# A change to a kernel

A Trainium2 kernel in raw Bass. Each change is traced through the code before it is run; then its result is given, and at the end why.

## The inputs

From the reference program:

~~~python
kernel_name = 'mk_macaron_d2_jaxref_r8_ef87c6'
~~~

The reference program's inputs, by name, type and shape:

~~~text
L0_attn_x: float32 [16, 256, 128]
L0_attn_qkv_weight: float32 [384, 128]
L0_attn_proj_weight: float32 [128, 128]
L0_attn_proj_bias: float32 [128]
L0_ffn_k0: bool [256, 512]
L0_ffn_k1: bool [512, 512]
L0_ffn_k2: bool [512, 128]
L0_ffn_s0: float32 []
L0_ffn_s1: float32 []
L0_ffn_s2: float32 []
L1_attn_past_states: float32 [2, 1, 256, 128]
L1_attn_Wq: float32 [128, 128]
L1_attn_bq: float32 [128]
L1_attn_Wk: float32 [128, 128]
L1_attn_bk: float32 [128]
L1_attn_Wv: float32 [128, 128]
L1_attn_bv: float32 [128]
L1_attn_Wo: float32 [128, 128]
L1_attn_bo: float32 [128]
L1_attn_Wrq: float32 [128, 128]
L1_attn_brq: float32 [128]
L1_attn_Wrk: float32 [128, 128]
L1_attn_brk: float32 [128]
L1_attn_Wrv: float32 [128, 128]
L1_attn_brv: float32 [128]
L1_attn_Wg: float32 [256, 128]
L1_attn_bg: float32 [128]
L1_ffn_Wr: float32 [128, 8]
L1_ffn_br: float32 [8]
L1_ffn_W1: float32 [8, 128, 512]
L1_ffn_b1: float32 [8, 512]
L1_ffn_W2: float32 [8, 512, 128]
L1_ffn_b2: float32 [8, 128]
~~~

## The kernel

This version passes the check below. Parts that the changes do not touch are left out, as marked.

~~~python
from contextlib import ExitStack
import concourse.bass as bass
from concourse import mybir
F32 = mybir.dt.float32
F32R = mybir.dt.float32r
U8 = mybir.dt.uint8
U32 = mybir.dt.uint32
ALU = mybir.AluOpType
ACT = mybir.ActivationFunctionType
AX = mybir.AxisListType
P = 128
BATCH, SEQ, C = 16, 256, 128
# ... lines 13 to 17 left out
HB = 4
LN_EPS = 1e-5
LIN_EPS = 1e-15
NE = 8
NH = 16
D = C // NH
NG = 4
PAST = 2
SCALE = float(1.0 / (D ** 0.5))
BT = SEQ // P
# ... lines 28 to 30 left out
def stats_vector(v, nc, b, s, layer):
# ... lines 32 to 37 left out
    nc.vector.tensor_tensor(diff, even[:, :, 1], odd[:, :, 1], ALU.subtract).then_inc(done, 1)
# ... lines 39 to 65 left out
FFN_XT, FFN_Y, FFN_YT = 4, 5, 6
def ffn_tensor(pe, nc, b, s):
    bank = b.banks
    def turn_x(c):
# ... lines 70 to 72 left out
        for j in range(CT):
            mm = pe.transpose(bank[:, FFN_XT, P * j:P * j + P], b.xn[:, j, :], b.ident[:, :])
        mm.then_inc(s["xt_full"], 1)
    def first(c):
# ... lines 77 to 83 left out
    def middle(c, m):
        for k in range(HB):
# ... lines 86 to 89 left out
            mm = pe.matmul(bank[:, m, :], w, b.h_lo[:, k, :], start=False, stop=k == HB - 1)
        mm.then_inc(s["z_full"], 1)
    def last(c):
        pe.wait_ge(s["y_copied"], c + 1)
        for k in range(HB):
            pe.wait_ge(s["z_split"], 8 * c + 5 + k)
            pe.matmul(bank[:, FFN_Y, :], b.k2[:, k, :], b.g_hi[:, k, :], start=k == 0, stop=False)
            mm = pe.matmul(bank[:, FFN_Y, :], b.k2[:, k, :], b.g_lo[:, k, :], start=False, stop=k == HB - 1)
        mm.then_inc(s["y_full"], 1)
    def turn_y(c):
        pe.wait_ge(s["y_copied"], c + 2)
        pe.wait_ge(s["x_added"], c + 1)
        for j in range(CT):
            mm = pe.transpose(bank[:, FFN_YT, P * j:P * j + P], b.y[:, P * j:P * j + P], b.ident[:, :])
        mm.then_inc(s["yt_full"], 1)
# ... lines 105 to 125 left out
def ffn_scalar(act, nc, b, s):
    bank = b.banks
    stats_scalar(act, nc, b, s)
    act.sem_inc(s["y_copied"], 1)
# ... lines 130 to 158 left out
def ffn_vector(v, nc, b, s, layer):
    bank = b.banks
    stats_vector(v, nc, b, s, layer)
    v.sem_inc(s["x_added"], 1)
# ... lines 163 to 168 left out
    def x_lo(c):
        v.wait_ge(s["x_hi"], c + 1)
        nc.vector.tensor_tensor(b.xl[:, :], bank[:, FFN_XT, :], b.xh[:, :].bitcast(F32),
                                ALU.subtract).then_inc(s["x_split"], 1)
    def relu_lo(n, m, hi, lo):
        v.wait_ge(s["z_hi"], n + 1)
        nc.vector.scalar_tensor_tensor(lo[:, m, :], bank[:, m, :], 0.0, hi[:, m, :].bitcast(F32),
                                       ALU.max, ALU.subtract).then_inc(s["z_split"], 1)
    def add(c):
        v.wait_ge(s["yt_full"], c + 1)
        xs = b.xc[:, bass.ds(c, 1), :]
        nc.vector.tensor_tensor(xs, xs, bank[:, FFN_YT:FFN_YT + 1, :], ALU.add).then_inc(s["x_added"], 1)
        v.wait_ge(s["x_added"], c + 2)
        for j in range(CT):
            nc.vector.bn_stats(b.bn[:, bass.ds(c * CT + j, 1), :], b.x[:, bass.ds(c * CT + j, 1), :]).then_inc(b.bn_done, 1)
# ... lines 184 to 209 left out
LIN_XT, LIN_Q, LIN_KV, LIN_SUM, LIN_NUM = 0, 1, 2, 4, 6
def lin_tensor(pe, nc, b, s):
    bank = b.banks
    with pe.Fori(0, NCH) as c:
        pe.wait_ge(s["xn_ready"], c + 1)
        pe.wait_ge(s["x_added"], c + 1)
        for j in range(CT):
            mm = pe.transpose(bank[:, LIN_XT, P * j:P * j + P], b.xn[:, j, :], b.ident[:, :])
        mm.then_inc(s["xt_full"], 1)
        pe.wait_ge(s["xt_ready"], c + 1)
        for half in range(2):
            for j in range(2):
                t = 2 * half + j
                mm = pe.matmul(bank[:, LIN_KV + half, 256 * j:256 * j + 256], b.xT[:, P * t:P * t + P],
                               b.wkv0[:, :], start=True, stop=True)
            mm.then_inc(s["kv_full"], 1)
        pe.matmul(bank[:, LIN_Q, :], b.wq0[:, :], b.xT[:, :], start=True, stop=True).then_inc(s["q_full"], 1)
        for e in range(2):
            pe.wait_ge(s["kv_ready"], 2 * c + e + 1)
            for j in range(2):
                t = 2 * e + j
                mm = pe.matmul(bank[:, LIN_SUM + e, 0:256], b.kv[:, t, 0:P], b.kv[:, t, P:3 * P],
                               start=j == 0, stop=j == 1)
            mm.then_inc(s["sum_full"], 1)
# ... lines 234 to 240 left out
        for e in range(2):
            pe.wait_ge(s["ratio_ready"], 2 * c + e + 1)
            for j in range(2):
# ... lines 244 to 246 left out
                mm = pe.matmul(bank[:, LIN_XT, P * t:P * t + P], b.ones[0:1, 0:P], b.pb0[0:1, :],
                               start=False, stop=True)
        mm.then_inc(s["y_full"], 1)
def lin_scalar(act, nc, b, s):
    bank = b.banks
# ... lines 252 to 262 left out
def lin_vector(v, nc, b, s, layer):
    bank = b.banks
    stats_vector(v, nc, b, s, layer)
    v.sem_inc(s["x_added"], 1)
# ... lines 267 to 269 left out
    def attend(c):
# ... lines 271 to 274 left out
        for e in range(2):
            v.wait_ge(s["ratio_full"], 2 * c + e + 1)
            sl = slice(SEQ * e, SEQ * e + SEQ)
            nc.vector.tensor_scalar(b.rec[:, sl], bank[:, LIN_NUM + e, SEQ:2 * SEQ], LIN_EPS, None, ALU.add).then_inc(s["den"], 1)
            v.wait_ge(s["den"], 2 * c + e + 1)
            nc.vector.reciprocal(b.rec[:, sl], b.rec[:, sl]).then_inc(s["inv"], 1)
# ... lines 281 to 283 left out
    def add(c):
        v.wait_ge(s["y_full"], c + 1)
        xs = b.xc[:, bass.ds(c, 1), :]
        nc.vector.tensor_tensor(xs, xs, bank[:, LIN_XT:LIN_XT + 1, :], ALU.add).then_inc(s["x_added"], 1)
        v.wait_ge(s["x_added"], c + 2)
        for j in range(CT):
            nc.vector.bn_stats(b.bn[:, bass.ds(c * CT + j, 1), :], b.x[:, bass.ds(c * CT + j, 1), :]).then_inc(b.bn_done, 1)
# ... lines 291 to 303 left out
MOE_XT, MOE_LG = 6, 7
MOE_Y, MOE_YT = (4, 6), (5, 7)
# ... lines 306 to 313 left out
def moe_gpsimd(pool, nc, b, s):
    w2 = b.w2_raw[:, :, :].rearrange("p k c -> p (k c)")
    def split(e, half, part):
# ... lines 317 to 320 left out
        else:
            pool.wait_ge(s["weights_hi"], 2 * e + part - 1)
            nc.gpsimd.tensor_tensor(w_lo, raw, w_hi.bitcast(F32), ALU.subtract).then_inc(s["weights_split"], 1)
    def hi(n):
        pool.wait_ge(s["z_gelu"], HB * n + HI_GPSIMD + 1 + HB)
        pool.wait_ge(s["h_used"], HB * n + HI_GPSIMD + 1)
        pool.sem_inc(s["passed"], 1)
        nc.gpsimd.tensor_copy(b.h_hi[:, HI_GPSIMD, :], b.h_raw[:, HI_GPSIMD, :]).then_inc(s["hi_gpsimd"], 1)
    def expert(e, half):
# ... lines 330 to 332 left out
        pool.sem_inc(s["passed"], 1)
# ... lines 334 to 338 left out
    pool.sem_inc(s["weights_split"], 2)
# ... lines 340 to 348 left out
def moe_tensor(pe, nc, b, s):
    bank = b.banks
    pe.sem_inc(s["h_used"], HB)
    pe.sem_inc(s["lg_full"], 1)
    pe.sem_inc(s["yt_full"], 1)
    with pe.Fori(0, NCH) as c:
        pe.wait_ge(s["xn_ready"], c + 1)
        pe.wait_ge(s["x_split"], c + 1)
        for j in range(CT):
            mm = pe.transpose(bank[:, MOE_XT, P * j:P * j + P], b.xn[:, j, :], b.ident[:, :])
        mm.then_inc(s["xt_full"], 1)
        pe.wait_ge(s["xt_ready"], c + 1)
        pe.wait_ge(s["lg_ready"], c + 1)
        for j in range(CT):
            mm = pe.matmul(bank[:, MOE_LG, NE * j:NE * j + NE], b.xT[:, P * j:P * j + P], b.wr[:, :],
                           start=True, stop=True)
        mm.then_inc(s["lg_full"], 1)
    def first(n, c, m, half):
# ... lines 367 to 381 left out
    def turn_y(n, parity):
        pe.wait_ge(s["y_copied"], n + 1 + 2)
        pe.wait_ge(s["x_added"], n + 1)
        for j in range(CT):
            mm = pe.transpose(bank[:, MOE_YT[parity], P * j:P * j + P], b.y[:, P * j:P * j + P], b.ident[:, :])
        mm.then_inc(s["yt_full"], 1)
    def step(e, c, parity, half, edge=None):
# ... lines 389 to 417 left out
def moe_scalar(act, nc, b, s):
    bank = b.banks
    stats_scalar(act, nc, b, s)
    act.sem_inc(s["z_gelu"], HB)
    act.sem_inc(s["y_copied"], 2)
# ... lines 423 to 429 left out
    def gelu(n, e, m):
        act.wait_ge(s["z_full"], HB * n + m + 1)
        act.wait_ge(s["h_split"], HB * n + m + 1)
        act.sem_inc(s["passed"], 1)
        nc.scalar.activation(b.h_raw[:, m, :], bank[:, m, :], ACT.Gelu,
                             bias=b.b1[:, bass.ds(4 * e + m, 1)]).then_inc(s["z_gelu"], 1)
    def hi(n, m):
        act.wait_ge(s["z_gelu"], HB * n + m + 1 + HB)
        act.wait_ge(s["h_used"], HB * n + m + 1)
        act.sem_inc(s["passed"], 1)
# ... lines 440 to 447 left out
    def y_copy(n, e, parity):
        act.wait_ge(s["h_used"], HB * n + HB + HB)
        act.wait_ge(s["yt_full"], n + 1)
        act.sem_inc(s["passed"], 1)
        nc.scalar.activation(b.y[:, :], bank[:, MOE_Y[parity], :], ACT.Identity,
                             bias=b.b2[:, bass.ds(e, 1)]).then_inc(s["y_copied"], 1)
    def expert(e, last=False):
# ... lines 455 to 468 left out
def moe_vector(v, nc, b, s, layer):
    bank = b.banks
    stats_vector(v, nc, b, s, layer)
    v.sem_inc(s["h_split"], HB)
    v.sem_inc(s["x_added"], 2)
    for name in ("x_split", "lg_ready"):
        v.sem_inc(s[name], 1)
# ... lines 476 to 480 left out
    def route(c):
        v.wait_ge(s["x_hi"], c + 1)
        nc.vector.tensor_tensor(b.xl_all[:, bass.ds(c * CH, CH)], bank[:, MOE_XT, :],
                                b.xh_all[:, bass.ds(c * CH, CH)].bitcast(F32), ALU.subtract).then_inc(s["x_split"], 1)
# ... lines 485 to 488 left out
        v.sem_inc(s["passed"], 1)
# ... lines 490 to 492 left out
        nc.vector.tensor_tensor(diff, b.top[:, :, 1], b.top[:, :, 0], ALU.subtract).then_inc(s["rt_diff"], 1)
# ... lines 494 to 525 left out
    def lo(n, m):
# ... lines 527 to 532 left out
        nc.vector.tensor_tensor(b.h_lo[:, m, :], b.h_raw[:, m, :], b.h_hi[:, m, :].bitcast(F32),
                                ALU.subtract).then_inc(s["h_split"], 1)
    def hi(n):
        v.wait_ge(s["z_gelu"], HB * n + HI_VECTOR + 1 + HB)
        v.wait_ge(s["h_used"], HB * n + HI_VECTOR + 1)
        v.sem_inc(s["passed"], 1)
        nc.vector.tensor_copy(b.h_hi[:, HI_VECTOR, :], b.h_raw[:, HI_VECTOR, :]).then_inc(s["hi_vector"], 1)
    def add(n, e, c, parity):
        v.wait_ge(s["yt_full"], n + 2)
        v.wait_ge(s["x_added"], n + 2)
        for j in range(CT):
            xs = b.x[:, bass.ds(c * CT + j, 1), :]
            ins = nc.vector.scalar_tensor_tensor(xs, bank[:, MOE_YT[parity]:MOE_YT[parity] + 1, P * j:P * j + P],
                                                 b.wfe[:, bass.ds(c * CT * NE + j * NE + e, 1)], xs,
                                                 ALU.mult, ALU.add)
        ins.then_inc(s["x_added"], 1)
    def step(n, e, c, parity):
# ... lines 550 to 572 left out
    step(n, NE - 2, NCH - 1, 1)
    step(n + 1, NE - 1, 0, 0)
    with v.Fori(0, NCH // 2 - 2) as i:
        step(n + 2 * i + 2, NE - 1, 2 * i + 1, 1)
        step(n + 2 * i + 3, NE - 1, 2 * i + 2, 0)
    step(n + NCH - 2, NE - 1, NCH - 3, 1)
    add(NE * NCH - 2, NE - 1, NCH - 2, 0)
    add(NE * NCH - 1, NE - 1, NCH - 1, 1)
    v.wait_ge(s["x_added"], NE * NCH + 2)
    with v.Fori(0, TILES) as t:
# ... lines 583 to 641 stand in the diff
            beside = side[g, (2 * n + u) % per_group]
            yield from beside[0:1]
            if n > 1:
# ... lines 645 to 662 stand in the diff
        self.n = {}
        self.mark = {}
    def add(self, key, k=1):
        self.n[key] = self.n.get(key, 0) + k
    def at(self, key):
# ... lines 668 to 685 stand in the diff
        pass
    elif kind in ("k", "q", "rq"):
        k.add("s")
        k.add("split")
        if kind == "k":
            k.add("masked")
    elif kind == "mix":
# ... lines 693 to 735 stand in the diff
    k = Counts()
    pe.sem_inc(s["pv_done"], P_SLOTS // 2)
    pe.sem_inc(s["flipped"], PV_SLOTS)
    pe.wait_ge(b.loaded["att"], 16 * b.n_loads["att"])
    pe.wait_ge(s["sel_ready"], 2)
    units = []
# ... lines 742 to 748 stand in the diff
        if uses_st:
            pe.wait_ge(s["st_free"], k.at("st") + 1)
            st = ST_BANK + 2 * k.slot("st", ST_SLOTS)
# ... lines 752 to 758 stand in the diff
                elif first:
                    pe.wait_ge(s["s_free"], k.mark["q", 0] + 1 + S_SLOTS)
                    pe.wait_ge(s["masked"], NG * k.at("prep") + NG + 1)
# ... lines 762 to 779 stand in the diff
            for n in range(4):
                h = 4 * g + 2 * (u % 2) + n // 2
                if kind == "own":
                    lhs, rhs = b.k_own[:, h, tiles[n % 2]], b.q_own[:, g, :]
                else:
                    at = SEQ * (u // 2) + P * (n % 2)
                    lhs, rhs = b.k_rec[:, h, at:at + P], b.q_rec[:, g, :]
                mm = pe.matmul(bank[:, st + n // 2, SEQ * (n % 2):SEQ * (n % 2) + SEQ], lhs, rhs,
                               start=True, stop=True)
# ... lines 789 to 806 stand in the diff
                mm = pe.transpose(bank[:, pv_bank, SEQ + P * j:SEQ + P * j + P],
                                  b.pvs[:, k.slot("flip", PV_SLOTS), tiles[j]], b.ident[:, :])
            mm.then_inc(s["flipped"], 1)
            k.mark["flip_" + kind] = k.at("flip")
        elif what == "past" and kind == "k":
            pe.matmul(out_s[0:QK, :], b.wrk[:, g, :], b.pastT[:, :], start=True, stop=True).then_inc(s["s_full"], 1)
        elif what == "past":
            for n in range(PAST * BT):
                out = bank[:, st, P * n:P * n + P]
                pe.matmul(out, b.pastT[:, P * n:P * n + P], b.wrv[:, :], start=True, stop=False)
# ... lines 817 to 823 stand in the diff
            w = {"k": b.wk, "q": b.wq, "rq": b.wrq}[kind]
            rhs = b.outT[:, :] if kind == "rq" else b.xT[:, 0:SEQ]
            pe.matmul(out_s[0:QK, 0:SEQ], w[:, g, :], rhs, start=True, stop=True).then_inc(s["s_full"], 1)
            k.mark[kind, g] = k.at("s")
        elif what == "prep" and kind == "x":
            pe.wait_ge(s["xn_ready"], k.at("prep") + 1)
            for j in range(BT):
                mm = pe.transpose(bank[:, st, tiles[j]], b.xn[:, j, :], b.ident[:, :])
            mm.then_inc(s["st_full"], 1)
            k.mark["xT"] = k.at("st")
        elif what == "prep" and kind == "v":
            for j in range(BT):
                mm = pe.matmul(bank[:, st, tiles[j]], b.xT[:, tiles[j]], b.wv[:, :], start=True, stop=True)
            mm.then_inc(s["st_full"], 1)
        elif what == "own" and kind == "ctx":
            pe.wait_ge(s["normed"], k.mark["flip_own"] + 1 + PV_SLOTS)
# ... lines 840 to 848 stand in the diff
            pe.wait_ge(s["normed"], k.mark["flip_start"] + PV_SLOTS)
            for j in range(BT):
                mm = pe.transpose(bank[:, st, tiles[j]], b.rctx[:, j, :], b.ident[:, :])
# ... lines 852 to 860 stand in the diff
            pe.transpose(out_s[:, 0:P], b.mixd[:, tiles[g]], b.ident[:, :]).then_inc(s["s_full"], 1)
    run_prologue(k, body)
    run_steps(pe, k, body)
def att_scalar(act, nc, b, s):
    bank = b.banks
    stats_scalar(act, nc, b, s)
# ... lines 867 to 873 stand in the diff
            act.wait_ge(s["pv_done"], k.at("save") + 1 + P_SLOTS // 2)
            act.wait_ge(s["flipped"], k.at("save") + 1)
            nc.scalar.copy(b.pvs[:, k.slot("save", PV_SLOTS), :], bank[:, pv_bank, 0:SEQ]).then_inc(s["pv_saved"], 1)
            return
        if kind in ("k", "q", "rq"):
            act.wait_ge(s["s_full"], k.at("s") + 1)
            width = PAST * SEQ if what == "past" else SEQ
            if what == "prep" and kind == "k":
                act.wait_ge(s["masked"], k.at("masked") - NG + 1)
            dst = {"k": b.k_parts, "q": b.q_own, "rq": b.q_rec}[kind]
            bias = b.brk if what == "past" else {"k": b.bk, "q": b.bq, "rq": b.brq}[kind]
            nc.scalar.activation(dst[0:QK, g, 0:width], bank[0:QK, S_BANK + k.slot("s", S_SLOTS), 0:width],
                                 ACT.Identity, bias=bias[0:QK, g:g + 1]).then_inc(s["s_hi"], 1)
            return
# ... lines 888 to 894 stand in the diff
            nc.scalar.activation(b.p[:, k.slot("unit", P_SLOTS), :].rearrange("p (a n) -> p a n", a=2),
                                 bank[:, st:st + 2, :], ACT.Exp, scale=SCALE).then_inc(s["st_free"], 1)
        elif what == "past":
            nc.scalar.copy(b.v_rec[:, :, :, 0:D],
                           bank[:, st, :].rearrange("p (n h d) -> p n h d", h=NH, d=D)).then_inc(s["st_free"], 1)
        elif kind == "v":
            nc.scalar.copy(b.v_own[:, :, :, 0:D],
                           bank[:, st, 0:SEQ].rearrange("p (n h d) -> p n h d", h=NH, d=D)).then_inc(s["st_free"], 1)
        elif kind == "x":
            nc.scalar.copy(b.xT[:, 0:SEQ], bank[:, st, 0:SEQ]).then_inc(s["st_free"], 1)
        elif what == "own" and kind == "ctx":
            nc.scalar.activation(b.ctxT[:, :], bank[:, st, 0:SEQ], ACT.Identity,
                                 bias=b.bv[:, 0:1]).then_inc(s["st_free"], 1)
        elif what == "fin" and kind == "ctx":
            nc.scalar.activation(b.rcT[:, :], bank[:, st, 0:SEQ], ACT.Identity,
                                 scale=1.0 / PAST).then_inc(s["st_free"], 1)
# ... lines 911 to 919 stand in the diff
    act.wait_ge(s["half_bg"], 1)
    run_prologue(k, body)
    run_steps(act, k, body)
def att_gpsimd(pool, nc, b, s):
    pool.wait_ge(b.loaded["att"], 16 * b.n_loads["att"])
# ... lines 925 to 935 stand in the diff
            for h in range(4):
                out = b.k_rec[0:QK, 4 * g + h, :] if what == "past" else b.k_own[0:QK, 4 * g + h, :]
                width = PAST * SEQ if what == "past" else SEQ
                ins = nc.gpsimd.tensor_scalar(out, b.k_parts[0:QK, g, 0:width].bitcast(F32), b.headmask[0:QK, h:h + 1],
                                              1.0, ALU.mult, ALU.mult)
            ins.then_inc(s["masked"], 1)
    run_prologue(k, body)
    run_steps(pool, k, body)
def att_vector(v, nc, b, s, layer):
    bank = b.banks
    stats_vector(v, nc, b, s, layer)
    v.sem_inc(s["s_free"], S_SLOTS)
    v.sem_inc(s["normed"], PV_SLOTS)
    v.wait_ge(b.loaded["att"], 16 * b.n_loads["att"])
    nc.vector.tensor_copy(b.k_rec[QK:P, :, :].rearrange("p h (a n) -> p (h a) n", a=PAST),
                          b.sel[QK:P, NH:NH + NH * PAST, None].to_broadcast([32, NH * PAST, SEQ])).then_inc(s["sel_ready"], 1)
    nc.vector.tensor_scalar(b.bg[:, :], b.bg[:, :], 0.5, None, ALU.mult).then_inc(s["half_bg"], 1)
    k = Counts()
    def xn(entry):
        for j in range(BT):
            ins = normalise(nc, b, b.xn[:, j, :], bass.ds(entry * BT + j, 1))
        ins.then_inc(s["xn_ready"], 1)
    xn(0)
    def body(what, kind, g, u, t, e):
# ... lines 960 to 976 stand in the diff
        elif kind in ("k", "q", "rq"):
            v.wait_ge(s["s_hi"], k.at("split") + 1)
            width = PAST * SEQ if what == "past" else SEQ
            dst = {"k": b.k_parts, "q": b.q_own, "rq": b.q_rec}[kind]
            bias = b.brk if what == "past" else {"k": b.bk, "q": b.bq, "rq": b.brq}[kind]
            rows = slice(32, 64) if kind == "k" else slice(64, 96)
            part = dst[rows, g, 0:width]
            nc.vector.scalar_tensor_tensor(part, src[rows, 0:width], bias[rows, g:g + 1], part.bitcast(F32),
                                           ALU.add, ALU.subtract).then_inc(s["s_free"], 1)
        elif what == "flip":
            n = k.at("flip")
# ... lines 988 to 993 left out
            ctx = b.ctx if kind == "own" else b.rctx
            out = ctx[:, :, 32 * g:32 * g + 32].rearrange("p j (h d) -> p j h d", d=D)
            inv = inv[:, :, :, None].to_broadcast([P, BT, 4, D])
            if kind == "own" or u == 0:
                nc.vector.tensor_tensor(out, acc[:, :, :, 0:D], inv, ALU.mult).then_inc(s["normed"], 1)
            else:
                nc.vector.tensor_tensor(b.rec_tmp[:, :, :, :], acc[:, :, :, 0:D], inv, ALU.mult).then_inc(s["scaled"], 1)
                v.wait_ge(s["scaled"], k.at("scaled") + 1)
                nc.vector.tensor_tensor(out, out, b.rec_tmp[:, :, :, :], ALU.add).then_inc(s["normed"], 1)
        elif what == "fin" and kind == "ctx":
# ... lines 1004 to 1022 stand in the diff
            nc.vector.bn_stats(b.bn[:, bass.ds(tile, 1), :], xs).then_inc(b.bn_done, 1)
    run_prologue(k, body)
    run_steps(v, k, body)
def macaron(nc, a, out):
    with ExitStack() as ctx:
        def sb(name, shape, dt=F32):
            return ctx.enter_context(nc.sbuf_tensor(name, shape, dt))
        def sems(prefix, names):
            return {n: ctx.enter_context(nc.semaphore(f"{prefix}_{n}")) for n in names}
# ... lines 1032 to 1063 left out
        b.wkv0 = sb("wkv0", [P, 2 * C])
        b.wp0 = sb("wp0", [P, C])
        b.pb0 = sb("pb0", [1, C])
        b.blockmask = sb("blockmask", [P, 2 * C])
# ... lines 1068 to 1071 left out
        b.rec, b.ratio, b.qT = (work[:, n * CH:(n + 1) * CH] for n in (4, 5, 6))
# ... lines 1073 to 1091 left out
        b.wg = sb("wg", [P, 2, C])
# ... lines 1093 to 1097 left out
        b.q_own, b.q_rec = (sb(n, [P, NG, SEQ], F32R) for n in ("q_own", "q_rec"))
        b.k_parts = sb("k_parts", [QK, NG, PAST * SEQ], F32R)
        b.m_own, b.m_rec = (sb(n, [P, BT, QK + P], F32R) for n in ("m_own", "m_rec"))
        b.mx_own = sb("mx_own", [P, BT, 4])
        b.mx_rec = sb("mx_rec", [P, BT, 8])
        b.p = work[:, :].rearrange("p (k n) -> p k n", k=P_SLOTS)
        b.v_own = sb("v_own", [P, BT, NH, VW])
        b.v_rec = sb("v_rec", [P, PAST * BT, NH, VW])
        b.pvs = sb("pvs", [P, 2, SEQ])
# ... lines 1107 to 1113 stand in the diff
            "ffn": [(b.k0u[:, :, :], a["L0_ffn_k0"].rearrange("(h p) n -> p h n", p=P)),
                    (b.k1u[:, :, :], a["L0_ffn_k1"].rearrange("(k p) n -> p k n", p=P)),
                    (b.k2u[:, :, :], a["L0_ffn_k2"].rearrange("(k p) n -> p k n", p=P)),
                    (b.sc[:, 0:3], a["s_cols"]), (b.ident[:, :], a["ident"])],
            "lin": [(b.wq0[:, :], a["wqkv0_t"][:, 0:C]), (b.wkv0[:, :], a["wqkv0_t"][:, C:3 * C]),
                    (b.wp0[:, :], a["wproj0_t"]), (b.pb0[:, :], a["L0_attn_proj_bias"].rearrange("(o f) -> o f", o=1)),
                    (b.blockmask[:, :], a["blockmask"])],
# ... lines 1121 to 1136 left out
        x_in = [ctx.enter_context(nc.semaphore(f"x_in{c}")) for c in range(NCH)]
        b.bn_done = ctx.enter_context(nc.semaphore("bn_done"))
        x_out = ctx.enter_context(nc.semaphore("x_out"))
# ... lines 1140 to 1173 left out
        def _(pool):
            nc.gpsimd.memset(b.ones[:, :], 1.0).then_inc(setup["fills"], 1)
            nc.gpsimd.memset(b.kv[:, :, 2 * C:3 * C], 1.0).then_inc(setup["fills"], 1)
            nc.gpsimd.memset(b.v_own[:, :, :, D:D + 1], 1.0).then_inc(setup["fills"], 1)
            nc.gpsimd.memset(b.v_rec[:, :, :, D:D + 1], 1.0).then_inc(setup["fills"], 1)
            nc.gpsimd.memset(b.v_own[:, :, :, D + 1:VW], 0.0).then_inc(setup["fills"], 1)
            nc.gpsimd.memset(b.v_rec[:, :, :, D + 1:VW], 0.0).then_inc(setup["fills"], 1)
            nc.gpsimd.memset(b.m_own[:, :, :].bitcast(F32), 0.0).then_inc(setup["fills"], 1)
            nc.gpsimd.memset(b.m_rec[:, :, :].bitcast(F32), 0.0).then_inc(setup["fills"], 1)
# ... lines 1183 to 1200 left out
        def _(v):
# ... lines 1202 to 1207 left out
            nc.vector.tensor_tensor(sign, pos, neg, ALU.subtract).then_inc(setup["signs"], 1)
# ... lines 1209 to 1212 left out
            nc.vector.tensor_tensor(b.k0f[:, :], b.k0u[:, 0, :], b.k0u[:, 1, :], ALU.subtract).then_inc(setup["diff"], 1)
# ... lines 1214 to 1287 left out
~~~

## The check

Each version is built for the chip and then run in the instruction-level simulator with its race detector on. The run must end, and the outputs must be finite and agree with the reference within bounds. A version can fail by a data race, a semaphore race, a deadlock, NaN or inf, wrong values, a read of memory that it has not written, or a refusal by the build. The simulator fills memory that was never written with NaN and refuses most reads of bytes that still belong to an earlier tile. The race detector takes semaphore waits and drains, with what follows from them, as order. Queue order serves between TensorE's matmuls and transposes, except in the row-tile case below; on another engine it does not order a compute instruction's write after an earlier compute instruction's read, whatever the distance. It also counts as data races, when nothing orders them, two engines on one PSUM bank and 32-partition quadrant, reads included; two matmuls from different row tiles of one tiling mode into one bank and quadrant; and two Pool instructions in which different Q7 cores both read or both write the same 16 partitions, the cores being counted from each operand's start partition. A wait on an engine's compute instruction covers its earlier compute instructions. Most reads of SBUF or PSUM bytes last written under another tensor's name are refused, padding included.

## Change 1, to the kernel above

~~~diff
--- before.py
+++ after.py
@@ -583,59 +583,68 @@
         nc.vector.bn_stats(b.bn[:, bass.ds(t, 1), :], b.x[:, bass.ds(t, 1), :]).then_inc(b.bn_done, 1)
 ATT_SEMS = STATS_SEMS + ["xn_ready", "sel_ready", "s_full", "s_hi", "s_free", "st_full", "st_free", "masked",
                          "shift_hi", "shift_cols", "pv_done", "pv_saved", "flipped", "inv", "scaled", "normed",
-                         "half_bg", "kept", "mix"]
+                         "half_bg", "kept", "kept_older", "mix"]
 S_BANK, ST_BANK, PV_BANK = 0, 2, 6
 QK = 96
 S_SLOTS, ST_SLOTS, PV_SLOTS = 2, 2, 2
 P_SLOTS = 6
 def maxima(kind, g):
-    return [("max", kind, g, h, t) for h in range(4 if kind == "rec" else 2) for t in range(BT)]
-def step_order(own, rec, prep, fin):
+    return [("max", kind, g, h, t) for h in range(4 if kind in ("rec", "rnext") else 2) for t in range(BT)]
+def step_order(own, mid, rec, prep, fin):
     kinds = (["own"] if own else []) + (["rec"] if rec else [])
     if not kinds:
         yield from (("fin", kind, g, 0, 0) for kind, g in (("ctx", 0), ("gate", 0), ("mix", 0), ("mix", 1)))
         return
     pairs = [(kind, g, half) for g in range(NG) for kind in kinds for half in range(PAST if kind == "rec" else 1)]
     per_group = 2 * len(pairs) // NG
+    last_at = per_group - 1
     side = {(g, at): [] for g in range(NG) for at in range(per_group)}
-    start = []
+    tail_turn = []
     for g in range(NG):
-        if own:
-            ahead = maxima("own", g + 1) if g + 1 < NG else maxima("next", 0) if prep else []
-            turn = [("turn", "own", g + 1, 0, 0)] if g + 1 < NG else [("turn", "next", 0, 0, 0)] if prep else []
+        ahead = rec_next = turn = rec_turn = []
+        if own and (g + 1 < NG or prep):
+            name = ("own", g + 1) if g + 1 < NG else ("next", 0)
+            ahead, turn = maxima(*name), [("shift",) + name + (0, 0), ("turn",) + name + (0, 0)]
+        if rec and g + 1 < NG or mid and g + 1 == NG:
+            name = ("rec", g + 1) if g + 1 < NG else ("rnext", 0)
+            rec_next, rec_turn = maxima(*name), [("shift",) + name + (0, 0), ("turn",) + name + (0, 0)]
         if own and rec:
-            rec_now, rec_next = maxima("rec", g), maxima("rec", g + 1) if g + 1 < NG else []
-            side[g, 0] += rec_now[6:8] if g > 0 else rec_now[2:4]
-            side[g, 1] += rec_now[4:8] if g == 0 else []
-            side[g, 1] += ahead[0:1] + [("turn", "rec", g, 0, 0)] + ahead[1:2]
-            side[g, 2] += ahead[2:4]
-            side[g, 3] += rec_next[0:2] + turn
-            side[g, 4] += rec_next[2:4]
-            side[g, 5] += rec_next[4:6]
-            start += rec_now[0:2] if g == 0 else []
+            side[g, 1] += ahead[0:3]
+            side[g, 2] += ahead[3:4] + turn[0:1]
+            side[g, 3] += rec_next[0:2] + turn[1:2] + rec_next[2:3]
+            side[g, 4] += rec_next[3:4]
+            side[g, 5] += rec_next[4:7]
+            if g + 1 < NG:
+                side[g + 1, 0] += rec_next[7:8] + rec_turn[0:1]
+                side[g + 1, 1] += rec_turn[1:2]
         elif own:
-            side[g, 0] += ahead
-            side[g, 1] += turn
+            side[g, 0] += ahead + turn[0:1]
+            side[g, 1] += rec_next[0:1] + turn[1:2] + rec_next[1:7]
         else:
-            ahead = maxima("rec", g + 1) if g + 1 < NG else []
             for at in range(4):
-                side[g, at] += ahead[2 * at:2 * at + 2]
-            side[g, 3] += [("turn", "rec", g + 1, 0, 0)] if ahead else []
-            start += maxima("rec", 0) + [("turn", "rec", 0, 0, 0)] if g == 0 else []
+                side[g, at] += rec_next[2 * at:2 * at + 2]
+            if g + 1 < NG:
+                side[g, 3] += rec_turn
+        if g + 1 == NG and rec_next:
+            tail_turn = [rec_next[7:8] if own else [], rec_turn[0:1], rec_turn[1:2]]
     if fin:
-        start += [("fin", "ctx", 0, 0, 0)]
-        side[0, 0] += [("fin", "gate", 0, 0, 0)]
-        for j in range(BT):
-            side[1, 2 + j] += [("fin", "mix", j, 0, 0)]
-    if rec:
-        side[1, 3] += [("keep", "out", 0, 0, 0)]
+        side[0, 0] += [("fin", "ctx", 0, 0, 0)]
+        side[0, 2] += [("fin", "gate", 0, 0, 0)]
+        side[1, 0] += [("fin", "mix", 0, 0, 0)]
+        side[1, last_at] += [("fin", "mix", 1, 0, 0)]
+    if mid or rec:
+        side[1, last_at] += [("keep", "out", 0, 0, 0)]
     if prep:
         side[0, 0] += [("norm", "x", 0, 0, 0)]
         side[0, 1] += [("prep", "x", 0, 0, 0)]
-        for g in range(NG - 1):
+    for g in range(NG - 1):
+        if prep:
             side[g + 1, 0] += [("prep", "k", g, 0, 0)]
             side[g + 1, 1] += [("prep", "q", g, 0, 0)]
-    yield from start
+        if mid:
+            side[g + 1, min(4, last_at)] += [("mid", "rq", g, 0, 0)]
+    if mid:
+        yield "mid", "out", 0, 0, 0
     for n, (kind, g, half) in enumerate(pairs):
         for u in range(2):
             yield "unit", kind, g, 2 * half + u, 0
@@ -645,18 +654,33 @@
                 yield ("flip" if u else "save",) + pairs[n - 2] + (0,)
             if n > 0 and u:
                 yield ("pv",) + pairs[n - 1] + (0,)
-            yield from beside[1:]
-    before, last = pairs[-2] + (0,), pairs[-1] + (0,)
-    own_last = [("own", "ctx", 0, 0, 0), ("own", "out", 0, 0, 0)] if own else [None, None]
-    early = own_last if rec else [None, None]
-    late = [None, None] if rec else own_last
-    last_k, last_q, v = [(("prep",) + what + (0, 0)) if prep else None
-                         for what in (("k", NG - 1), ("q", NG - 1), ("v", 0))]
-    rq = [("own", "rq", g, 0, 0) if own else None for g in range(NG)]
-    tail = [last_k, early[0], ("save",) + before, ("pv",) + last, early[1], last_q, ("flip",) + before, v,
-            ("save",) + last]
-    tail += rq[0:2] + [("flip",) + last] + rq[2:4] if rec else [("flip",) + last] + late + rq
-    yield from (event for event in tail if event)
+                yield from beside[1:2]
+                yield ("pv",) + pairs[n - 1] + (1,)
+                yield from beside[2:]
+            else:
+                yield from beside[1:]
+    before, last = pairs[-2], pairs[-1]
+    own_ctx = [("own", "ctx", 0, 0, 0)] if own else []
+    last_max, last_shift, last_turn = tail_turn or ([], [], [])
+    last_k, last_q, v = [[("prep",) + what + (0, 0)] if prep else [] for what in (("k", NG - 1), ("q", NG - 1), ("v", 0))]
+    yield from last_max
+    yield from last_shift
+    yield from last_k
+    if rec:
+        yield from own_ctx
+    yield ("save",) + before + (0,)
+    yield ("pv",) + last + (0,)
+    yield from last_turn
+    yield ("pv",) + last + (1,)
+    yield from last_q
+    yield ("flip",) + before + (0,)
+    yield from v
+    yield ("save",) + last + (0,)
+    if mid:
+        yield "mid", "rq", NG - 1, 0, 0
+    yield ("flip",) + last + (0,)
+    if not rec:
+        yield from own_ctx
 class Counts:
     def __init__(self):
         self.base = {}
@@ -668,18 +692,20 @@
         return self.base.get(key, 0) + self.n.get(key, 0)
     def slot(self, key, slots):
         return self.n.get(key, 0) % slots
-def count_event(k, what, kind, u):
+def count_event(k, what, kind, u, t):
     if what == "max":
         k.add("s")
     elif what == "turn":
         k.add("st")
         k.add("turn")
+    elif what == "shift":
+        k.add("shift")
     elif what == "unit":
         k.add("st")
         k.add("unit")
         k.add("unit_pair", u % 2)
     elif what in ("pv", "save", "flip"):
-        k.add(what)
+        k.add(what, 1 if what != "pv" or t == 1 else 0)
         if what == "flip" and kind == "rec" and u == 1:
             k.add("scaled")
     elif what in ("keep", "norm"):
@@ -693,43 +719,40 @@
         k.add("s")
     else:
         k.add("st")
-def walk(k, kinds, body, e=0):
-    own, rec, prep, fin = (name in kinds for name in ("own", "rec", "prep", "fin"))
-    k.own, k.rec, k.prep, k.fin = own, rec, prep, fin
+STAGES = ("own", "mid", "rec", "fin", "prep")
+def walk(k, stages, body, e=0):
+    own, mid, rec, fin, prep = (name in stages for name in STAGES)
+    k.own, k.mid, k.rec, k.fin, k.prep = own, mid, rec, fin, prep
     k.mark = {"s_start": k.at("s"), "st_start": k.at("st"), "flip_start": k.at("flip")}
-    for what, kind, g, u, t in step_order(own, rec, prep, fin):
+    for what, kind, g, u, t in step_order(own, mid, rec, prep, fin):
         body(what, kind, g, u, t, e)
-        count_event(k, what, kind, u)
-    for name in ("own", "rec", "prep", "fin"):
-        k.add(name, int(name in kinds))
-STEADY = ("own", "rec", "prep", "fin")
+        count_event(k, what, kind, u, t)
+    for name in STAGES:
+        k.add(name, int(name in stages))
 def run_steps(eng, k, body):
     walk(k, ("own", "prep"), body, 0)
-    walk(k, ("own", "rec", "prep"), body, 1)
+    walk(k, ("own", "mid", "prep"), body, 1)
+    walk(k, ("own", "mid", "rec", "prep"), body, 2)
     per = Counts()
-    walk(per, STEADY, lambda *event: None)
+    walk(per, STAGES, lambda *event: None)
     before = dict(k.n)
-    with eng.Fori(0, BATCH - 3) as i:
+    with eng.Fori(0, BATCH - 4) as i:
         k.base = {key: i * n for key, n in per.n.items()}
-        walk(k, STEADY, body, i + 2)
+        walk(k, STAGES, body, i + 3)
     k.base = {}
-    k.n = {key: before.get(key, 0) + (BATCH - 3) * n for key, n in per.n.items()}
-    walk(k, ("own", "rec", "fin"), body, BATCH - 1)
-    walk(k, ("rec", "fin"), body, BATCH)
-    walk(k, ("fin",), body, BATCH + 1)
+    k.n = {key: before.get(key, 0) + (BATCH - 4) * n for key, n in per.n.items()}
+    walk(k, ("own", "mid", "rec", "fin"), body, BATCH - 1)
+    walk(k, ("mid", "rec", "fin"), body, BATCH)
+    walk(k, ("rec", "fin"), body, BATCH + 1)
+    walk(k, ("fin",), body, BATCH + 2)
 def run_prologue(k, body):
-    for g in range(NG):
-        body("past", "k", g, 0, 0, 0)
-        count_event(k, "past", "k", 0)
-    body("past", "v", 0, 0, 0, 0)
-    count_event(k, "past", "v", 0)
+    events = [("past", "k", g, 0, 0) for g in range(NG)] + [("past", "v", 0, 0, 0)]
     for kind, groups in (("x", 1), ("k", NG), ("q", NG), ("v", 1)):
-        for g in range(groups):
-            body("prep", kind, g, 0, 0, 0)
-            count_event(k, "prep", kind, 0)
-    for event in maxima("next", 0) + [("turn", "next", 0, 0, 0)]:
+        events += [("prep", kind, g, 0, 0) for g in range(groups)]
+    events += maxima("next", 0) + [("shift", "next", 0, 0, 0), ("turn", "next", 0, 0, 0)]
+    for event in events:
         body(*event, 0)
-        count_event(k, *event[0:2], 0)
+        count_event(k, event[0], event[1], 0, 0)
     k.add("prep")
 def att_tensor(pe, nc, b, s):
     bank = b.banks
@@ -742,7 +765,7 @@
     tiles = [slice(P * j, P * j + P) for j in range(BT)]
     def body(what, kind, g, u, t, e):
         uses_s = what == "max" or kind in ("k", "q", "rq", "mix")
-        uses_st = what in ("turn", "unit", "prep", "own", "past", "fin") and not uses_s
+        uses_st = what in ("turn", "unit", "prep", "own", "mid", "past", "fin") and not uses_s
         if uses_s:
             pe.wait_ge(s["s_free"], k.at("s") + 1)
             out_s = bank[:, S_BANK + k.slot("s", S_SLOTS), :]
@@ -752,7 +775,7 @@
         pv_bank = PV_BANK + k.slot(what, PV_SLOTS)
         if what == "max":
             first = u == 0 and t == 0
-            if kind != "rec":
+            if kind in ("own", "next"):
                 if first and kind == "own":
                     pe.wait_ge(s["s_free"], k.mark["s_start"] + S_SLOTS)
                     pe.wait_ge(s["masked"], NG * k.at("prep") + g + 1)
@@ -762,18 +785,21 @@
                 lhs, rhs = b.q_own[0:QK, g, tiles[t]], b.k_own[0:QK, 4 * g + 2 * u:4 * g + 2 * u + 2, :]
             else:
                 if first:
-                    pe.wait_ge(s["s_free"], k.mark["s_start"] + S_SLOTS - (NG - 1 if g == 0 else 0))
+                    at = k.mark["s_start"] if kind == "rec" else k.mark["rq", 0] + 1
+                    pe.wait_ge(s["s_free"], at + S_SLOTS)
                 lhs, rhs = b.q_rec[0:QK, g, tiles[t]], b.k_rec[0:QK, 4 * g + u, :]
             pe.matmul(out_s, lhs, rhs, start=True, stop=True).then_inc(s["s_full"], 1)
         elif what == "turn":
-            pe.wait_ge(s["shift_cols"], k.at("turn") + 1)
-            cols = b.m_rec if kind == "rec" else b.m_own
+            pe.wait_ge(s["shift_cols"], k.mark["shift_" + kind] + 1)
+            cols = b.m_rec if kind in ("rec", "rnext") else b.m_own
             for j in range(BT):
                 mm = pe.transpose(bank[:, st, tiles[j]], cols[:, j, 32 * g:32 * g + P].bitcast(F32), b.ident[:, :])
             mm.then_inc(s["st_full"], 1)
             k.mark["turn_" + kind, g] = k.at("st")
+        elif what == "shift":
+            k.mark["shift_" + kind] = k.at("shift")
         elif what == "unit":
-            if kind == "own" and g == 0 and u == 0:
+            if g == 0 and u == 0:
                 pe.wait_ge(s["st_free"], k.mark["st_start"] + ST_SLOTS)
             elif u == 0:
                 pe.wait_ge(s["st_free"], k.mark["turn_" + kind, g] + 1 + ST_SLOTS)
@@ -789,18 +815,19 @@
             mm.then_inc(s["st_full"], 1)
             units.append(k.at("st"))
         elif what == "pv":
-            pe.wait_ge(s["st_free"], units[1] + 1 + ST_SLOTS)
-            del units[0:2]
-            pe.wait_ge(s["normed"], k.at("pv") + 1)
+            if t == 0:
+                pe.wait_ge(s["st_free"], units[1] + 1 + ST_SLOTS)
+                del units[0:2]
+                pe.wait_ge(s["normed"], k.at("pv") + 1)
             first = 2 * k.n.get("pv", 0) % P_SLOTS
-            for tc in range(BT):
-                for j in range(4):
-                    h = 4 * g + j
-                    val = b.v_own[:, tc, h, :] if kind == "own" else b.v_rec[:, BT * u + tc, h, :]
-                    at = ((j % 2) * BT + tc) * SEQ
-                    mm = pe.matmul(bank[32 * j:32 * j + 32, pv_bank, 0:SEQ], val, b.p[:, first + j // 2, at:at + SEQ],
-                                   start=tc == 0, stop=tc == BT - 1)
-            mm.then_inc(s["pv_done"], 1)
+            for j in range(4):
+                h = 4 * g + j
+                val = b.v_own[:, t, h, :] if kind == "own" else b.v_rec[:, BT * u + t, h, :]
+                at = ((j % 2) * BT + t) * SEQ
+                mm = pe.matmul(bank[32 * j:32 * j + 32, pv_bank, 0:SEQ], val, b.p[:, first + j // 2, at:at + SEQ],
+                               start=t == 0, stop=t == BT - 1)
+            if t == BT - 1:
+                mm.then_inc(s["pv_done"], 1)
         elif what == "flip":
             pe.wait_ge(s["pv_saved"], k.at("flip") + 1)
             for j in range(BT):
@@ -817,7 +844,7 @@
                 mm = pe.matmul(out, b.ones[0:1, 0:P], b.brv[0:1, :], start=False, stop=True)
             mm.then_inc(s["st_full"], 1)
         elif kind in ("k", "q", "rq"):
-            if kind == "rq":
+            if kind == "rq" and g == 0:
                 pe.wait_ge(s["st_free"], k.mark["out"] + 1 + ST_SLOTS)
             elif kind == "k":
                 pe.wait_ge(s["st_free"], k.mark["xT"] + 1 + ST_SLOTS)
@@ -840,9 +867,8 @@
             for j in range(BT):
                 mm = pe.transpose(bank[:, st, tiles[j]], b.ctx[:, j, :], b.ident[:, :])
             mm.then_inc(s["st_full"], 1)
-            k.mark["ctx"] = k.at("st")
-        elif what == "own" and kind == "out":
-            pe.wait_ge(s["st_free"], k.mark["ctx"] + 1 + ST_SLOTS)
+        elif what == "mid" and kind == "out":
+            pe.wait_ge(s["st_free"], k.mark["st_start"] + ST_SLOTS)
             pe.matmul(bank[:, st, 0:SEQ], b.wo[:, :], b.ctxT[:, :], start=True, stop=True).then_inc(s["st_full"], 1)
             k.mark["out"] = k.at("st")
         elif what == "fin" and kind == "ctx":
@@ -852,9 +878,9 @@
             mm.then_inc(s["st_full"], 1)
             k.mark["rctx"] = k.at("st")
         elif what == "fin" and kind == "gate":
-            pe.wait_ge(s["kept"], k.at("fin") + 1)
+            pe.wait_ge(s["kept_older"], k.at("fin") + 1)
             pe.wait_ge(s["st_free"], k.mark["rctx"] + 1 + ST_SLOTS)
-            pe.matmul(bank[:, st, 0:SEQ], b.wg[:, 0, :], b.out_kept[:, :], start=True, stop=False)
+            pe.matmul(bank[:, st, 0:SEQ], b.wg[:, 0, :], b.out_older[:, :], start=True, stop=False)
             pe.matmul(bank[:, st, 0:SEQ], b.wg[:, 1, :], b.rcT[:, :], start=False, stop=True).then_inc(s["st_full"], 1)
         elif what == "fin" and kind == "mix":
             pe.wait_ge(s["mix"], 3 * k.at("fin") + 3)
@@ -867,7 +893,7 @@
     act.sem_inc(s["st_free"], ST_SLOTS)
     k = Counts()
     def body(what, kind, g, u, t, e):
-        if what in ("max", "pv", "flip", "keep", "norm") or kind == "mix":
+        if what in ("max", "shift", "pv", "flip", "keep", "norm") or kind == "mix":
             return
         if what == "save":
             pv_bank = PV_BANK + k.slot("save", PV_SLOTS)
@@ -888,7 +914,7 @@
         st = ST_BANK + 2 * k.slot("st", ST_SLOTS)
         act.wait_ge(s["st_full"], k.at("st") + 1)
         if what == "turn":
-            q = b.q_rec if kind == "rec" else b.q_own
+            q = b.q_rec if kind in ("rec", "rnext") else b.q_own
             nc.scalar.copy(q[QK:P, g, :], bank[QK:P, st, 0:SEQ]).then_inc(s["st_free"], 1)
         elif what == "unit":
             act.wait_ge(s["pv_done"], k.at("unit_pair") + 1)
@@ -911,9 +937,9 @@
         elif what == "fin" and kind == "gate":
             nc.scalar.activation(b.th[:, :], bank[:, st, 0:SEQ], ACT.Tanh, bias=b.bg[:, 0:1],
                                  scale=0.5).then_inc(s["st_free"], 1)
-        elif what == "own" and kind == "out":
+        elif what == "mid" and kind == "out":
             if k.rec:
-                act.wait_ge(s["kept"], k.at("rec") + 1)
+                act.wait_ge(s["kept"], k.at("mid"))
             nc.scalar.activation(b.outT[:, :], bank[:, st, 0:SEQ], ACT.Identity,
                                  bias=b.bo[:, 0:1]).then_inc(s["st_free"], 1)
     nc.scalar.copy(b.k_own[QK:P, :, :], b.sel[QK:P, 0:NH, None].to_broadcast([32, NH, SEQ])).then_inc(s["sel_ready"], 1)
@@ -925,11 +951,19 @@
     k = Counts()
     def body(what, kind, g, u, t, e):
         if what == "keep":
-            pool.wait_ge(s["st_free"], k.mark["st_start"] + ST_SLOTS)
             if k.fin:
                 pool.wait_ge(s["mix"], 3 * k.at("fin") + 3)
-            pool.sem_inc(s["passed"], 1)
-            nc.gpsimd.tensor_copy(b.out_kept[:, :], b.outT[:, :]).then_inc(s["kept"], 1)
+            if k.rec:
+                pool.wait_ge(s["kept"], k.at("mid"))
+                pool.sem_inc(s["passed"], 1)
+                nc.gpsimd.tensor_copy(b.out_older[:, :], b.out_kept[:, :]).then_inc(s["kept_older"], 1)
+                pool.wait_ge(s["kept_older"], k.at("rec") + 1)
+            if k.mid:
+                pool.wait_ge(s["st_free"], k.mark["out"] + 1 + ST_SLOTS)
+                pool.sem_inc(s["passed"], 1)
+                nc.gpsimd.tensor_copy(b.out_kept[:, :], b.outT[:, :]).then_inc(s["kept"], 1)
+        elif kind == "out":
+            k.mark["out"] = k.at("st")
         elif kind == "k":
             pool.wait_ge(s["s_free"], k.at("s") + 1 + S_SLOTS)
             pool.sem_inc(s["passed"], 1)
@@ -960,17 +994,17 @@
         src = bank[:, S_BANK + k.slot("s", S_SLOTS), :]
         if what == "max":
             v.wait_ge(s["s_full"], k.at("s") + 1)
-            out = b.mx_rec if kind == "rec" else b.mx_own
+            out = b.mx_rec if kind in ("rec", "rnext") else b.mx_own
             nc.vector.reduce_max(out[:, t, 2 * u:2 * u + 2], src.rearrange("p (a n) -> p a n", a=2),
                                  AX.X).then_inc(s["s_free"], 1)
             k.mark["max_" + kind] = k.at("s")
-        elif what == "turn":
+        elif what == "shift":
             v.wait_ge(s["s_free"], k.mark["max_" + kind] + 1 + S_SLOTS)
-            mx, cols = (b.mx_rec, b.m_rec) if kind == "rec" else (b.mx_own, b.m_own)
-            at, step = QK + 32 * g, 2 if kind == "rec" else 4
+            mx, cols = (b.mx_rec, b.m_rec) if kind in ("rec", "rnext") else (b.mx_own, b.m_own)
+            at, step = QK + 32 * g, 2 if kind in ("rec", "rnext") else 4
             hi, lo = cols[:, :, at:at + 16:step], cols[:, :, at + 1:at + 16:step]
             nc.vector.tensor_copy(hi, mx[:, :, :]).then_inc(s["shift_hi"], 1)
-            v.wait_ge(s["shift_hi"], k.at("turn") + 1)
+            v.wait_ge(s["shift_hi"], k.at("shift") + 1)
             nc.vector.tensor_tensor(lo, mx[:, :, :], hi.bitcast(F32), ALU.subtract).then_inc(s["shift_cols"], 1)
         elif what == "norm":
             xn(e + 1)
@@ -1004,19 +1038,19 @@
             k.mark["rcT"] = k.at("st")
         elif what == "fin" and kind == "gate":
             n = 3 * k.at("fin")
-            v.wait_ge(s["kept"], k.at("fin") + 1)
+            v.wait_ge(s["kept_older"], k.at("fin") + 1)
             v.wait_ge(s["st_free"], k.mark["rcT"] + 1 + ST_SLOTS)
-            nc.vector.tensor_tensor(b.mixd[:, :], b.rcT[:, :], b.out_kept[:, :], ALU.subtract).then_inc(s["mix"], 1)
+            nc.vector.tensor_tensor(b.mixd[:, :], b.rcT[:, :], b.out_older[:, :], ALU.subtract).then_inc(s["mix"], 1)
             v.wait_ge(s["mix"], n + 1)
             v.wait_ge(s["st_free"], k.at("st") + 1 + ST_SLOTS)
             nc.vector.scalar_tensor_tensor(b.mixd[:, :], b.th[:, :], 1.0, b.mixd[:, :],
                                            ALU.add, ALU.mult).then_inc(s["mix"], 1)
             v.wait_ge(s["mix"], n + 2)
-            nc.vector.scalar_tensor_tensor(b.mixd[:, :], b.mixd[:, :], 0.5, b.out_kept[:, :],
+            nc.vector.scalar_tensor_tensor(b.mixd[:, :], b.mixd[:, :], 0.5, b.out_older[:, :],
                                            ALU.mult, ALU.add).then_inc(s["mix"], 1)
         elif what == "fin" and kind == "mix":
             v.wait_ge(s["s_full"], k.at("s") + 1)
-            tile = (e - 2) * BT + g
+            tile = (e - 3) * BT + g
             xs = b.x[:, bass.ds(tile, 1), :]
             nc.vector.tensor_tensor(xs, xs, src[:, None, 0:P], ALU.add).then_inc(s["s_free"], 1)
             v.wait_ge(s["s_free"], k.at("s") + 1 + S_SLOTS)
@@ -1107,7 +1141,8 @@
         b.inv = sb("inv", [P, 2, BT, 4])
         b.rec_tmp = sb("rec_tmp", [P, BT, 4, D])
         b.ctx, b.rctx = sb("ctx", [P, BT, C]), sb("rctx", [P, BT, C])
-        b.outT, b.out_kept = (sb(n, [P, SEQ]) for n in ("outT", "out_kept"))
+        b.outT = sb("outT", [P, SEQ])
+        b.out_kept, b.out_older = b.wkv0[:, :], b.blockmask[:, :]
         b.th, b.mixd, b.ctxT = b.y[:, 0:SEQ], b.y[:, SEQ:2 * SEQ], b.xT[:, SEQ:2 * SEQ]
         b.rcT = b.xn[:, BT:2 * BT, :].rearrange("p j f -> p (j f)")
         loads = {
~~~

### Trace

1. The hunks in order.
- The semaphore list gains `kept_older`.
- `step_order` is rewritten: a `mid` stage, `shift` split from `turn`, kinds `rec`/`rnext`, `fin` moved into `side`, and `pv` as two events (t=0, 1).
- `count_event`, `walk`, `run_steps` and `run_prologue` get five stages, three warm-up walks, 12 loop trips and four drain walks.
- `att_tensor`: waits for `max`, `turn`, `unit`; a half-pv; `mid out`; the gate reads `out_older`.
- `att_scalar`: `turn`/`mid out`, with a `kept` wait.
- `att_gpsimd`: `keep` does two copies.
- `att_vector`: `shift`, the gate on `out_older`, tile `(e - 3) * BT + g`.
- Allocation: `out_kept` and `out_older` become `b.wkv0[:, :]` and `b.blockmask[:, :]`.

2. Stage alignment. The walks are e=0 (own, prep), 1 (+mid), 2 (+rec), 3..14 in the loop, 15 (own, mid, rec, fin), 16 (mid, rec, fin), 17 (rec, fin), 18 (fin). That gives own 0..15, mid 1..16, rec 2..17 and fin 3..18, sixteen each. The last `fin` tile is (18-3)*2+1 = 31. `norm` calls `xn(e + 1)`, last at e=14, entry 15. The batches line up.

3. Static slots inside `Fori`. `slot` uses `self.n` only, so each trip must add a multiple of the slot count. `s`: max own/next 16, rec/rnext 32, k 4, q 4, rq 4, mix 2, total 62, even. `st`: turns 8, units 24, x and v 2, own ctx 1, mid out 1, fin ctx and gate 2, total 38, even. `pv` counts only at t=1: 12, and 2*12 mod 6 = 0. Save and flip are 12 each. The slots hold. `k.n` is rebuilt from `per.n`, whose keys cover every counter used.

4. Index bounds of `side`. Own+rec: per_group 6, last_at 5; own alone: 2; rec alone: 4. `side[0, 2]` with fin exists in both fin layouts (6 and 4). `min(4, last_at)` gives 4, 1 and 3. Own+rec at g=3 skips `side[g + 1, ...]` under `if g + 1 < NG`, and the eighth maximum goes to `tail_turn`. The shared `[]` is only sliced or rebound, never appended to. In rec alone all eight maxima are in `side`, and `rec_next[7:8] if own else []` avoids a repeat.

5. Is `outT` overwritten early? ACT writes it at `mid out`. Readers are PE's rq matmuls and Pool's copy. At e=2, `act.wait_ge(s["kept"], k.at("mid"))` waits for 1, which Pool gave in walk 1. At e=16 it waits for 15. PE's previous rq matmuls precede the new `out` matmul, whose `st_full` ACT awaits. PE reads only after `st_free >= mark["out"]+1+2` at rq g=0; groups 1 to 3 follow on PE. Both directions are closed.

6. `ctxT` now crosses walks: written at `own ctx`, read at the next walk's first event. PE waits for `st_start + ST_SLOTS`, which is every earlier ACT evacuation, since `st_free` starts at 2. The overwrite follows `st_full` of a later PE transpose. This is ordered.

7. The two copies in `keep`. At e=2: wait kept>=1, copy kept to older (`kept_older`=1), wait kept_older>=0+1, wait `st_free` for `out`, copy outT to kept. The wait between them orders the write of `out_kept` after its read, which matters because the check does not take queue order on Pool as ordering a compute instruction's write after an earlier compute instruction's read. All operands start at partition 0. At e=3, fin needs kept_older>=1 and reads batch 0: own at 0, outT/out_kept at 1, out_older at 2. Pool then waits mix>=3 before overwriting `out_older`. The second mix operation waited for the gate's `st_free`, so PE's read is done too. At e=17 `k.mid` is false, so only the older copy runs, kept_older=16. At e=18 fin needs 15+1 = 16, and that holds.

8. Is the storage legal? `wkv0` is [128, 2*128] F32, and its lin matmul uses the full [P, 256]. `blockmask` is [P, 2*C]. SEQ=256 fits both exactly. The copies write them under the same tensor before any fin read, so no foreign name is involved. Does lin still read them? Pool's first copy waits on `st_free`, counted by ACT after PE's att matmuls, which follow PE's lin reads; Vector's lin work is tied in through PE's `s_free` waits. The full layer order is left out. The printed loads place both only in `lin`, of layer 0. SBUF use falls by 2 KiB per partition.

9. `q_rec` reuse. rq g is emitted in group g+1 at 4, after rec units of group g; ACT writes after `s_full` of a PE matmul later than those reads. Are the maxima right? `rnext` waits `mark["rq", 0] + 1 + S_SLOTS`, meaning Vector's split of rq 0, which itself waited on ACT. `rec` for g=1..3 reads the previous walk's rq and waits `s_start + S_SLOTS`, covering rq 3 in the tail. rq g+1 comes in group g+2, after its maxima. In walk 1 `rnext` sits at (3,1) and rq 0 at (1,1). All closed.

10. `shift` split from `turn`. Could a later `reduce_max` overwrite `mx_rec` while the previous shift still reads it? Queue order does not settle that on Vector. The turn for g+1 sits at (g+1,1), PE there waits `shift_cols >= mark["shift_"+kind]+1`, and the maxima for g+2 start at (g+1,3); Vector's write waits their `s_full`. The own turn at (g,3) precedes the next own maxima at (g+1,1); in own alone the turn at (g,1) precedes (g+1,0). The tail turn precedes the next walk. Columns of `m_rec` for rnext (96..111) were read by turn rec 3 up to 223, but that turn at (3,1) precedes the rnext maxima on PE. The marks are set in the same walk as their use.

11. Units: rec g uses `mark["turn_rec", g]` from (g,1), before (g,2); g=0 uses `st_start`, which covers the tail turn of the previous walk. In rec alone the turn is at (g-1,3). No mark is missing.

12. Halved pv. At t=0 `start=True` per 32-partition quadrant, at t=1 accumulation. The Trainium skill's PSUM page says a `first_mm` clears the whole bank in its quadrants, so does anything else start in that bank between halves? Only `beside[1:2]` or `last_turn` lies between, in banks 0..5. The flip comes before t=0 in the loop, and after t=1 in the tail. The waits at t=0 cover both halves, and `pv_done` rises once at t=1, so ACT's save and slot-reuse counts stand.

13. Moved `fin ctx`, and the unmoved `own ctx`. `rctx` is transposed at (0,0); the first rec flip comes at n=3, or at n=2 in rec alone, and Vector's write follows a later PE transpose. Own ctx in the tail follows the flip of own 3 at n=11, u=1; in own alone it follows the last flip. `th` and `rcT` are reused behind the mix>=3*fin+3 wait, `mixd` behind Vector's `s_full` wait in `fin mix`.

14. Deadlock. Every engine walks one event order, and each wait names an earlier event or an earlier instruction of the same event: kept of the previous walk, kept_older of the previous rec walk, shift before turn. No cycle appears.

15. Weighing. No fault was followed to a failure. The riskiest new access is Pool's write of `out_older` over `blockmask` beside the gate's reads, closed by `pool.wait_ge(s["mix"], 3 * k.at("fin") + 3)`. The remaining doubt is the left-out layer order and hidden uses of the aliased buffers. The forecast is a pass.

Verdict before the run: it passes the check (chance of passing: 86 in 100).

### Result

The version passed the check.

## Why change 1 passed

A near version failed with a data race:

~~~text
RaceCondition: Single-core race (core 0)
READ(wkv0) without proper synchronization with prior op WRITE(wkv0) which is Pool instruction #413, but this READ is only synchronized with Pool instructions through #412.
Prior Instruction I-2800 :  PL TensorCopy out=[dt.float32@wkv0_set:[[256, 128], [1, 256]]] in=[dt.float32@outT_set:[[256, 128], [1, 256]]]  update:S[att_kept]++1
Current Instruction I-2803 :  PL TensorCopy out=[dt.float32@blockmask_set:[[256, 128], [1, 256]]] in=[dt.float32@wkv0_set:[[256, 128], [1, 256]]]  update:S[att_kept_older]++1
~~~

From that version to this one:

~~~diff
--- before.py
+++ after.py
@@ -954,6 +954,7 @@
             if k.fin:
                 pool.wait_ge(s["mix"], 3 * k.at("fin") + 3)
+            if k.rec:
+                pool.wait_ge(s["kept"], k.at("mid"))
                 pool.sem_inc(s["passed"], 1)
-            if k.rec:
                 nc.gpsimd.tensor_copy(b.out_older[:, :], b.out_kept[:, :]).then_inc(s["kept_older"], 1)
                 pool.wait_ge(s["kept_older"], k.at("rec") + 1)
~~~

The riskiest place is Pool's read of `out_kept` (now `wkv0`) after Pool's own copy in the previous walk. `pool.wait_ge(s["kept"], k.at("mid"))` orders it: 1 at e=2, 16 at e=17, each the count just reached.

The near version lacked that wait, and the message names the pair: outT to `wkv0`, #413, then `wkv0` to `blockmask`, synchronised only through #412. The printed waits explain #412. It is likely the copy to `out_older` at e=16, and the failing read is likely at e=17. There the `fin` chain waits `kept_older` >= 15, given at e=16, and Pool's `mix` wait carries that over, but nothing covers the following copy. With no `mid` at e=17, ACT does not wait on `kept` either. In earlier walks that ACT wait likely reached Pool through other semaphores; the message does not name the walk.

The deciding rule comes from the check text and the message: on Pool, queue order does not make a read safe after a write; a semaphore wait or an explicit drain must cover it. The GPSIMD page warns about different cores. Both operands start at partition 0, so each core rereads its own partitions; harm on a chip is not run and the page does not state it.

The trace in hindsight. Step 7 decided it: it traced `kept` >= 1 at e=2. It gave the ordering argument only to the later write of `out_kept`, not to its read, and step 15 named Pool's write of `out_older`, closed by the `mix` wait, as riskiest; the near version broke at the read.

One sentence of step 8 is false: "SBUF use falls by 2 KiB per partition". Only `out_kept`'s own allocation goes, 256 * 4 = 1024 bytes; `outT` keeps its own and `out_older` is new.

Step 8's question whether lin still reads the aliased buffers rested on left-out layer order. The pass settles that for the simulator. Step 14 asserted no cycle without counts; the run ended.

To carry over. When a change makes a Pool instruction read what an earlier Pool instruction wrote, check that a wait or an explicit drain covers that write in every warm-up and drain walk, where stages whose waits gave order indirectly may be absent.
